# A change to a kernel

A Trainium2 kernel in Tile for eight cores. Each change is traced through the code before it is run; then its result is given, and at the end why.

## The inputs

From the reference program:

~~~python
kernel_name = 'mk_seq_postln_d1_jaxref_r8_88e634'
~~~

The reference program's inputs, by name, type and shape, before any split over the cores:

~~~text
L0_attn_hidden_states: bfloat16 [4, 512, 256]
L0_attn_Wq: bfloat16 [256, 256]
L0_attn_Wk: bfloat16 [256, 256]
L0_attn_Wv: bfloat16 [256, 256]
L0_attn_Wb: bfloat16 [256, 8]
L0_attn_conv_q: bfloat16 [256, 4]
L0_attn_conv_k: bfloat16 [256, 4]
L0_attn_conv_v: bfloat16 [256, 4]
L0_attn_norm_w: bfloat16 [32]
L0_attn_Wo: bfloat16 [256, 256]
L0_ffn_Wr: bfloat16 [256, 8]
L0_ffn_Wg: bfloat16 [8, 256, 176]
L0_ffn_Wu: bfloat16 [8, 256, 176]
L0_ffn_Wd: bfloat16 [8, 176, 256]
~~~

## The kernel

This version passes the check below.

~~~python
import ml_dtypes
import numpy as np
from concourse import mybir
from concourse.libnrt import ArmIdentity, get_dma_mask_from_physical
BF = mybir.dt.bfloat16
F32 = mybir.dt.float32
U16 = mybir.dt.uint16
I32 = mybir.dt.int32
ALU = mybir.AluOpType
AX = mybir.AxisListType
ACT = mybir.ActivationFunctionType
POOL = mybir.EngineType.Pool
SP = mybir.EngineType.SP
P = 128
NE, NI = 8, 176
LN_EXP_TABLE, SILU_TABLE = 6, 18
LEVELS = (1, 2, 4, 8, 16)
def input_shard_spec():
    return {"L0_attn_hidden_states": (("core_a", "core_b"), "hbm", None)}
class Peer:
    def __init__(self, arm, rank, table):
        src = arm.pa
        dst = table[src.node_id, arm.logical - arm.logical % 8 + rank]
        assert dst.rid == src.rid
        self.to = dict(
            pid=dst.pnc,
            routing_id=dst.rid,
            dma_engine_mask=get_dma_mask_from_physical(src.phys, dst.phys),
        )
        self.n_in = bin(get_dma_mask_from_physical(dst.phys, src.phys)).count("1")
def core_table():
    arms = [ArmIdentity(k, n=512) for k in range(512)]
    return {(a.pa.node_id, a.logical): a.pa for a in arms}
def constants():
    i = np.arange(32)[:, None]
    j = np.arange(32)[None, :]
    def level(s):
        return (i // (2 * s) == j // (2 * s)) & (i // s % 2 == 1) & (j // s % 2 == 0)
    four = lambda m: np.tile(m.astype(np.float32), (4, 1))
    cols = {"i32": four(i == j), "ident": np.eye(P), "bd": np.kron(np.eye(4), np.ones((32, 32))) / 32.0}
    cols["ones"] = np.ones((P, 1))
    cols["m1"] = four(level(1))
    for s in LEVELS[1:]:
        cols[f"m{s}"] = four(level(s).T | (i == j))
    cols["below"] = four(i > j)
    cols["causal_t"] = four(i <= j)
    sel = np.zeros((P, NE * NI))
    for e in range(NE):
        sel[e, e * NI : (e + 1) * NI] = -0.5
    cols["esel"] = sel
    at, off = {}, 0
    for k, v in cols.items():
        at[k] = (off, v.shape[1])
        off += v.shape[1]
    return np.concatenate(list(cols.values()), axis=1).astype(ml_dtypes.bfloat16), at
def kernel(tc, ins, outs):
    nc = tc.nc
    table = core_table()
    ins = {k.removeprefix("L0_"): v for k, v in ins.items()}
    x, out = ins["attn_hidden_states"], outs[0]
    pe, dve, act, pool, sp = nc.tensor, nc.vector, nc.scalar, nc.gpsimd, nc.sync
    with (
        tc.sbuf_pool(name="sb", bufs=1) as sb,
        tc.psum_pool(name="ps", bufs=1) as ps_pool,
        tc.manual_schedule(),
    ):
        count = [0]
        def T(name, shape, dtype=BF):
            return sb.tile(list(shape), dtype, name=name)
        def PS(shape, tag, dtype=F32):
            count[0] += 1
            bufs = {"m": 6, "c": 1, "o": 1}[tag]
            return ps_pool.tile(list(shape), dtype, name=f"ps_{tag}_{count[0]}", tag=tag, bufs=bufs)
        def act_table(index):
            act.add_instruction(
                mybir.InstLoadActFuncSet(
                    name=nc.get_next_instruction_name(), ins=[], outs=[], act_func_set_id=index
                )
            )
        cnp, at = constants()
        cdram = nc.inline_tensor(cnp, name="consts")
        cst = T("cst", list(cnp.shape))
        ncst = at["esel"][0]
        def C(name):
            o, n = at[name]
            return cst[:, o : o + n]
        W = {n: T("w" + n, [P, 2, 256]) for n in "kvq"}
        CW = {n: T("cw" + n, [P, 2, 4]) for n in "kvq"}
        xt = T("xt", [P, 2, 256])
        wb = T("wb", [P, 2, 8])
        wo = T("wo", [P, 2, 256])
        nw = T("nw", [P, 1])
        wr = T("wr", [P, 2, 8])
        wg = T("wg", [P, 2, NE * NI])
        wu = T("wu", [P, 2, NE * NI])
        wd = T("wd", [P, 11, 256])
        def load_w(eng, n):
            eng.dma_start(out=W[n][:], in_=ins["attn_W" + n].rearrange("(t p) c -> p t c", p=P))
        def load_cw(eng, n):
            eng.dma_start(out=CW[n][:], in_=ins["attn_conv_" + n].rearrange("(g p) i -> p g i", p=P))
        sp.dma_start(out=xt[:], in_=x[0].rearrange("(t p) d -> p t d", p=P))
        act.dma_start(out=cst[:, :ncst], in_=cdram[:, :ncst])
        load_cw(sp, "k")
        load_w(sp, "k")
        load_w(act, "v")
        load_cw(sp, "q")
        load_w(sp, "q")
        load_cw(sp, "v")
        sp.dma_start(out=wb[:], in_=ins["attn_Wb"].rearrange("(t p) h -> p t h", p=P))
        sp.dma_start(out=wo[:], in_=ins["attn_Wo"].rearrange("(t p) c -> p t c", p=P))
        for q in range(4):
            sp.dma_start(out=nw[32 * q : 32 * q + 32, :], in_=ins["attn_norm_w"].rearrange("(p o) -> p o", o=1))
        sp.dma_start(out=wr[:], in_=ins["ffn_Wr"].rearrange("(t p) h -> p t h", p=P))
        sp.dma_start(out=cst[:, ncst:], in_=cdram[:, ncst:])
        for dst, src in ((wg, "ffn_Wg"), (wu, "ffn_Wu")):
            for t in range(2):
                sp.dma_start(
                    out=dst[:, t, :].rearrange("p (e i) -> p e i", e=NE),
                    in_=ins[src][:, P * t : P * t + P, :].rearrange("e p i -> p e i"),
                )
        sp.dma_start(out=wd[:], in_=ins["ffn_Wd"].rearrange("e i h -> (e i) h").rearrange("(j p) h -> p j h", p=P))
        halo_in = T("halo_in", [P, 6])
        s_in = T("s_in", [P, 64])
        every = T("every", [P, 2, 8, 256])
        warm = T("warm", [P, 512])
        eps = T("eps", [P, 2], F32)
        st = T("st", [P, 2, 5, 2, 64])
        sbd = T("sbd", [P, 16, 2, P])
        cpad = T("cpad", [P, 2, P])
        dve.memset(warm[:], 0.0)
        pool.memset(halo_in[:], 0.0)
        pool.memset(s_in[:], 0.0)
        dve.memset(sbd[:], 0.0)
        act_table(SILU_TABLE)
        quad = lambda t, q: t[32 * q : 32 * q + 32]
        w_ps = PS([P, 512], "o")
        for k in range(40):
            q = k % 4
            pe.matmul(quad(w_ps, q)[:, :256], quad(warm, q)[:, :32], quad(warm, q)[:, :256], start=True, stop=True)
        def spin(n, cols=512):
            w = PS([P, cols], "m")
            for _ in range(n):
                pe.matmul(w[:], warm[:, 0:P], warm[:, :cols], start=True, stop=True)
        def spin_tiles(w, cols):
            for q in range(4):
                pe.matmul(quad(w, q), quad(warm, q)[:, :32], quad(warm, q)[:, :cols], start=True, stop=True)
        ident = C("ident")
        ov = out.rearrange("b (h t p) d -> p t (b h) d", p=P, t=2)
        CG = lambda m, n=16: C(m).unsqueeze(1).to_broadcast([P, n, 32])
        flat = lambda t: t[:].rearrange("p a b -> p (a b)")
        with tc.collective(
            replica_groups=[list(range(8))], shared_outs=[halo_in[:], s_in[:], every[:]], sems=4
        ) as cc:
            diag = T("diag", [P, 3, 2, 4, P])
            def make_diag(eng, jn, g):
                eng.tensor_tensor(
                    out=diag[:, jn, g],
                    in0=ident.unsqueeze(1).to_broadcast([P, 4, P]),
                    in1=CW["kvq"[jn]][:, g, :].unsqueeze(2).to_broadcast([P, 4, P]),
                    op=ALU.mult,
                )
            make_diag(dve, 0, 0)
            make_diag(dve, 0, 1)
            xT = T("xT", [P, 2, 256])
            halo_out = T("halo_out", [P, 6])
            xT_ps = [PS([P, 256], "m", BF) for _ in range(2)]
            for kt in range(2):
                for t in range(2):
                    pe.transpose(xT_ps[kt][:, P * t : P * t + P], xt[:, t, P * kt : P * kt + P], ident)
                act.copy(xT[:, kt, :], xT_ps[kt][:])
            spin(1)
            pool.tensor_copy(halo_out[:].rearrange("p (a b) -> p a b", a=2), xT[:, :, 253:256])
            sem_halo, sem_s, sem_y0, sem_y1 = cc.sems
            def pair_send(dst, src, sem):
                for arm in tc.SwitchCoreId([POOL]):
                    rank = arm.logical % 8
                    peer = Peer(arm, rank ^ 1, table)
                    if rank % 2 == 0:
                        cc.remote_dma(dst[:], src[:], remote_sem=sem, **peer.to)
                    else:
                        cc.wait_inc(sem, peer.n_in, acquire=[dst[:]])
            pair_send(halo_in, halo_out, sem_halo)
            pr = T("pr", [P, 6, 260])
            halo_ps = PS([P, 6, 3], "c")
            wb_rep = T("wb_rep", [P, 2, 8, 32])
            nd = T("nd", [P, 16, 64])
            M1 = T("M1", [P, 16, 32])
            def project(jn):
                pss = [PS([P, 256], "m") for _ in range(2)]
                for g in range(2):
                    for kt in range(2):
                        pe.matmul(
                            pss[g][:], W["kvq"[jn]][:, kt, P * g : P * g + P], xT[:, kt, :], start=kt == 0, stop=kt == 1
                        )
                act.copy(pr[:, 2 * jn, 3:259], pss[0][:])
                (act.copy if jn == 1 else dve.tensor_copy)(pr[:, 2 * jn + 1, 3:259], pss[1][:])
            by_hg = lambda t: t.rearrange("p (c h) i -> p h c i", h=2)
            tok = lambda t: t.rearrange("p h (c i) -> p h c i", i=32)
            def convolve(jn, dst, first=lambda: None):
                ps = PS([P, 2, 256], "m")
                for i in (3, 2, 1, 0):
                    for g in range(2):
                        pe.matmul(
                            ps[:, g, :], diag[:, jn, g, i, :], pr[:, 2 * jn + g, i : i + 256],
                            start=i == 3 and g == 0, stop=i == 0, skip_group_check=True,
                        )
                    if i == 3:
                        first()
                act.activation(by_hg(dst), tok(ps[:]), ACT.Silu)
            kq = T("kq", [P, 16, 64])
            vT = T("vT", [P, 16, 32])
            kT, qT = kq[:, :, 0:32], kq[:, :, 32:64]
            project(0)
            project(2)
            make_diag(pool, 2, 1)
            pool.memset(eps[:, 0:1], 32 * 1e-5 * 1e-6)
            pool.memset(eps[:, 1:2], 1e-5)
            pool.memset(cpad[:], 0.0)
            def halo():
                for jn in range(3):
                    for g in range(2):
                        for kt in range(2):
                            pe.matmul(
                                halo_ps[:, 2 * jn + g, :],
                                W["kvq"[jn]][:, kt, P * g : P * g + P],
                                halo_in[:, 3 * kt : 3 * kt + 3],
                                start=kt == 0,
                                stop=kt == 1,
                            )
                dve.tensor_copy(pr[:, :, 0:3], halo_ps[:])
            act.copy(wb_rep[:], wb[:].unsqueeze(3).to_broadcast([P, 2, 8, 32]))
            convolve(0, kT, halo)
            make_diag(dve, 2, 0)
            ksq = T("ksq", [P, 16, 32])
            dve.tensor_tensor(out=ksq[:], in0=kT, in1=kT, op=ALU.mult)
            beta_ps = PS([P, 2, 256], "m")
            for g in range(2):
                for kt in range(2):
                    pe.matmul(
                        beta_ps[:, g, :],
                        wb_rep[:, kt, 4 * g : 4 * g + 4, :].rearrange("p h r -> p (h r)"),
                        xT[:, kt, :],
                        start=kt == 0,
                        stop=kt == 1,
                    )
            bs = T("bs", [P, 2, 256])
            act.activation(bs[:], beta_ps[:], ACT.Tanh, scale=0.5)
            bt = T("bt", [P, 16, 32])
            dve.transpose(by_hg(bt[:]), tok(bs[:]))
            make_diag(pool, 1, 0)
            make_diag(pool, 1, 1)
            convolve(2, qT)
            HALF = [[(g, q) for g in range(8 * h, 8 * h + 8) for q in range(4)] for h in range(2)]
            over = lambda t, h: t[:, 8 * h : 8 * h + 8].unsqueeze(2).to_broadcast([P, 8, 32])
            hs_ = [slice(0, 8), slice(8, 16)]
            pool.tensor_copy(M1[:], CG("i32"))
            pool.tensor_copy(nd[:].rearrange("p g (a j) -> p (g a) j", a=2), CG("i32", 32))
            n_ps = PS([P, 16], "c")
            for g, q in HALF[0] + HALF[1]:
                pe.matmul(
                    quad(n_ps, q)[:, g : g + 1], quad(ksq, q)[:, g, :], quad(C("ones"), q), start=True, stop=True
                )
            project(1)
            a_ps = []
            for h in range(2):
                a = PS([P, 8, 64], "m")
                for g, q in HALF[h]:
                    pe.matmul(
                        quad(a, q)[:, g - 8 * h, :], quad(kq, q)[:, g, 0:32], quad(kq, q)[:, g, :], start=True, stop=True
                    )
                a_ps.append(a)
            ne = T("ne", [P, 16], F32)
            kr = T("kr", [P, 16], F32)
            nbeta = T("nbeta", [P, 16], F32)
            bp = T("bp", [P, 16], F32)
            yb = T("yb", [P, 16], I32)
            y0 = T("y0", [P, 16], F32)
            pk = T("pk", [P, 16, 64])
            pkb = T("pkb", [P, 16, 64])
            na = T("na", [P, 16, 32])
            vp = T("vp", [P, 16, 32])
            ptr = T("ptr", [P, 16, 32])
            E = T("E", [P, 16, 32])
            dve.tensor_scalar(out=ne[:], in0=n_ps[:], scalar1=1e-6, scalar2=None, op0=ALU.add)
            dve.tensor_scalar(out=nbeta[:], in0=bt[:, :, 0], scalar1=1.0, scalar2=-0.5, op0=ALU.add, op1=ALU.mult)
            dve.reciprocal(kr[:], ne[:])
            dve.tensor_scalar(out=yb[:], in0=ne[:].bitcast(I32), scalar1=1, scalar2=None, op0=ALU.logical_shift_right)
            dve.tensor_tensor(out=bp[:], in0=nbeta[:], in1=kr[:], op=ALU.mult)
            dve.tensor_scalar(
                out=y0[:].bitcast(I32), in0=yb[:], scalar1=-1, scalar2=0x5F3759DF, op0=ALU.mult, op1=ALU.add
            )
            convolve(1, vT[:])
            for k in range(2):
                t1, t2, t3, y1 = (T(f"nt{k}{m}", [P, 16], F32) for m in "abcd")
                pool.tensor_tensor(out=t1[:], in0=y0[:], in1=y0[:], op=ALU.mult)
                pool.tensor_tensor(out=t2[:], in0=t1[:], in1=ne[:], op=ALU.mult)
                pool.tensor_scalar(out=t3[:], in0=t2[:], scalar1=-0.5, scalar2=1.5, op0=ALU.mult, op1=ALU.add)
                pool.tensor_tensor(out=y1[:], in0=t3[:], in1=y0[:], op=ALU.mult)
                y0 = y1
            sk = T("sk", [P, 16], F32)
            pool.tensor_tensor(out=sk[:], in0=y0[:], in1=nbeta[:], op=ALU.mult)
            qsq = T("qsq", [P, 16, 32])
            bdq = T("bdq", [P, P])
            wos = T("wos", [P, 2, 256])
            nwf = T("nwf", [P, 1], F32)
            identf = T("identf", [P, P], F32)
            wrf = T("wrf", [P, 2, 8], F32)
            wsv = T("wsv", [P, 16, 32])
            mt = T("mt", [P, 16, 32])
            qt = T("qt", [P, 16, 32])
            l_ps = [PS([P, 8, 64], "m") for _ in range(2)]
            xt_ps = [PS([P, 8, 32], "m") for _ in range(2)]
            sem = lambda n: [tc.alloc_semaphore(f"{n}{h}") for h in range(2)]
            made, kept, turned = sem("made"), sem("kept"), sem("turned")
            masked, copied = tc.alloc_semaphore("masked"), tc.alloc_semaphore("copied")
            packed = tc.alloc_semaphore("packed")
            done = {(packed, 6): [pk, vp, pkb, kq, vT, bp, sk, ptr, cst], (masked, 4): [na, M1, *a_ps], (copied, 2): [ptr, *a_ps]}
            for h in range(2):
                done[(made[h], 7)] = [nd, E, l_ps[h], xt_ps[h]]
                done[(kept[h], 6)] = [nd, l_ps[h], wsv, pkb, pk]
                done[(turned[h], 7)] = [E, xt_ps[h], l_ps[h], wsv, nd, na, M1, bp, cst]
            with tc.tile_critical(name="levels", done=done):
                with pe.Fori(0, 7) as i:
                    for h in range(2):
                        pe.wait_ge(turned[h], i + 1)
                        pe.wait_ge(kept[h], i)
                        for g, q in HALF[h]:
                            pe.matmul(
                                quad(xt_ps[h], q)[:, g - 8 * h, :], quad(nd, q)[:, g, 0:32], quad(E, q)[:, g, :],
                                start=True, stop=True,
                            )
                        for g, q in HALF[h]:
                            mm = pe.matmul(
                                quad(l_ps[h], q)[:, g - 8 * h, :], quad(E, q)[:, g, :], quad(nd, q)[:, g, :],
                                start=True, stop=True,
                            )
                        mm.then_inc(made[h], 1)
                for h in range(2):
                    dve.tensor_tensor(
                        out=na[:, hs_[h]], in0=a_ps[h][:, :, 0:32], in1=over(bp, h), op=ALU.mult
                    ).then_inc(masked, 1)
                    act.wait_ge(masked, h + 1)
                    act.copy(ptr[:, hs_[h]], a_ps[h][:, :, 32:64]).then_inc(copied, 1)
                for h in range(2):
                    dve.wait_ge(masked, h + 1)
                    dve.copy_predicated(
                        M1[:, hs_[h]], CG("m1", 8).bitcast(U16), na[:, hs_[h]]
                    ).then_inc(masked, 1)
                for h in range(2):
                    dve.wait_ge(masked, h + 3)
                    dve.transpose(E[:, hs_[h]], M1[:, hs_[h]])
                    dve.copy_predicated(
                        nd[:, hs_[h], 0:32], CG("below", 8).bitcast(U16), na[:, hs_[h]]
                    ).then_inc(turned[h], 1)
                pool.wait_ge(packed, 1)
                for h in range(2):
                    pool.tensor_tensor(
                        out=pkb[:, hs_[h], 32:64], in0=pk[:, hs_[h], 0:32], in1=over(bp, h), op=ALU.mult
                    )
                pool.wait_ge(packed, 2)
                for h in range(2):
                    pool.tensor_tensor(
                        out=pkb[:, hs_[h], 0:32], in0=vp[:, hs_[h]], in1=over(sk, h), op=ALU.mult
                    ).then_inc(packed, 1)
                pool.wait_ge(copied, 2)
                for h in range(2):
                    pool.tensor_tensor(
                        out=pk[:, hs_[h], 32:64], in0=ptr[:, hs_[h]], in1=CG("causal_t", 8), op=ALU.mult
                    ).then_inc(packed, 1)
                for k in range(6):
                    for h in range(2):
                        s_ = hs_[h]
                        n_part, d_part = l_ps[h][:, :, 0:32], l_ps[h][:, :, 32:64]
                        dve.wait_ge(made[h], k + 1)
                        act.wait_ge(made[h], k + 1)
                        if k < 4:
                            e = dve.tensor_tensor(out=E[:, s_], in0=xt_ps[h][:], in1=CG(f"m{2 << k}", 8), op=ALU.mult)
                        elif k == 4:
                            e = dve.tensor_copy(E[:, s_], xt_ps[h][:])
                        else:
                            e = dve.tensor_copy(E[:, s_], d_part)
                        if k < 3:
                            n = act.copy(nd[:, s_, :], l_ps[h][:])
                        elif k == 3:
                            n = act.copy(nd[:, s_, 0:32], d_part)
                        elif k == 4:
                            act.wait_ge(packed, h + 3)
                            n = act.copy(nd[:, s_, :], pkb[:, s_, :])
                        else:
                            act.wait_ge(packed, h + 5)
                            n = act.copy(nd[:, s_, :], pk[:, s_, :])
                            if h == 0:
                                e = dve.tensor_copy(wsv[:, s_], n_part)
                            else:
                                e.then_inc(turned[h], 1)
                                act.wait_ge(turned[h], 7)
                                n = act.copy(wsv[:, s_], n_part)
                                e = None
                        if e is not None:
                            e.then_inc(turned[h], 1)
                        n.then_inc(kept[h], 1)
                    if k == 0:
                        dve.transpose(pk[:, :, 0:32], kT).then_inc(packed, 1)
                    elif k == 1:
                        dve.transpose(vp[:], vT[:]).then_inc(packed, 1)
            for h in range(2):
                act.copy(mt[:, hs_[h]], l_ps[h][:, :, 0:32])
            for seg in range(2):
                pool.memset(st[:, seg, 0, :, 0:32], 0.0)
                pool.tensor_copy(st[:, seg, 0, :, 32:64], CG("i32", 2))
            pool.tensor_tensor(out=qsq[:], in0=qT, in1=qT, op=ALU.mult)
            pool.tensor_scalar(out=bdq[:], in0=C("bd"), scalar1=32 * 32 * 1e-5, scalar2=None, op0=ALU.mult)
            pool.tensor_scalar(out=nwf[:], in0=nw[:], scalar1=-1.0, scalar2=None, op0=ALU.mult)
            pool.tensor_copy(identf[:], ident)
            pool.tensor_scalar(out=wrf[:], in0=wr[:], scalar1=0.5, scalar2=None, op0=ALU.mult)
            s_ps = [PS([P, 2, 64], "c"), PS([P, 2, 64], "m")]
            o_ps = PS([P, 16, 32], "o")
            for seg in range(2):
                for q in range(4):
                    pe.matmul(
                        quad(s_ps[seg], q)[:], quad(C("i32"), q), quad(st, q)[:, seg, 0],
                        start=True, stop=False, skip_group_check=True,
                    )
            def own_part(c):
                for hg in range(2):
                    g = 2 * c + hg
                    for q in range(4):
                        pe.matmul(
                            quad(o_ps, q)[:, g, :], quad(wsv, q)[:, g, :], quad(pk, q)[:, g, 32:64],
                            start=g == 0, stop=False, skip_group_check=True,
                        )
            def spread(h, qs):
                for q in qs:
                    dve.tensor_copy(
                        quad(sbd, q)[:, hs_[h], :, 32 * q : 32 * q + 32],
                        quad(st, q)[:, h, 0:4].rearrange("p c h (s v) -> p (c h) s v", s=2),
                    )
            for k in range(4):
                for seg in range(2):
                    for hg in range(2):
                        g = 8 * seg + 2 * k + hg
                        for q in range(4):
                            pe.matmul(
                                quad(s_ps[seg], q)[:, hg, :], quad(mt, q)[:, g, :], quad(st, q)[:, seg, k, hg, :],
                                start=False, stop=False, skip_group_check=True,
                            )
                        for q in range(4):
                            pe.matmul(
                                quad(s_ps[seg], q)[:, hg, 0:32], quad(pk, q)[:, g, 0:32], quad(wsv, q)[:, g, :],
                                start=False, stop=False, skip_group_check=True,
                            )
                dve.tensor_copy(st[:, 0, k + 1], s_ps[0][:])
                act.copy(st[:, 1, k + 1], s_ps[1][:])
                own_part(k)
                own_part(4 + k)
                if k < 2:
                    dve.tensor_tensor(out=qt[:, hs_[k]], in0=l_ps[k][:, :, 32:64], in1=qT[:, hs_[k]], op=ALU.add)
                if k == 2:
                    spread(0, (0, 1))
            phiT = T("phiT", [P, 2, 2, 32])
            s_out = T("s_out", [P, 64])
            s_mid = T("s_mid", [P, 64])
            def compose(seg, state, dst):
                for hg in range(2):
                    for q in range(4):
                        pe.matmul(
                            quad(s_ps[seg], q)[:, hg, 0:32], quad(phiT, q)[:, seg, hg, :], state(q, hg),
                            start=False, stop=True, skip_group_check=True,
                        )
                dve.tensor_copy(dst[:].rearrange("p (h v) -> p h v", h=2), s_ps[seg][:, :, 0:32])
            dve.transpose(phiT[:, 1], st[:, 1, 4, :, 32:64])
            spread(0, (2, 3))
            compose(1, lambda q, hg: quad(st, q)[:, 0, 4, hg, 0:32], s_out)
            pair_send(s_in, s_out, sem_s)
            pool.tensor_scalar(out=wos[:], in0=wo[:], scalar1=nwf[:], scalar2=None, op0=ALU.mult)
            spread(1, range(4))
            dve.transpose(phiT[:, 0], st[:, 0, 4, :, 32:64])
            act_table(LN_EXP_TABLE)
            qh = T("qh", [P, 16, 32])
            qh_ps = [PS([P, 8, 32], "m") for _ in range(2)]
            a_out = [PS([P, 256], "m") for _ in range(2)]
            r_ps = [PS([P, 256], "m") for _ in range(2)]
            f = lambda t, h: t[:, hs_[h]].rearrange("p g i -> p (g i)")
            for h in range(2):
                for g in range(8 * h, 8 * h + 8):
                    pe.matmul(qh_ps[h][:, g - 8 * h, :], sbd[:, g, 1, :], qt[:, g, :], start=True, stop=True)
                    pe.matmul(o_ps[:, g, :], sbd[:, g, 0, :], qt[:, g, :], start=False, stop=False, skip_group_check=True)
                act.copy(qh[:, hs_[h]], qh_ps[h][:])
            for h in range(2):
                pe.matmul(r_ps[h][:], bdq[:], f(qsq, h), start=True, stop=False)
                pe.matmul(a_out[h][:], ident, xt[:, h, :], start=True, stop=False)
            on = T("on", [P, 2, 256])
            osq = T("osq", [P, 16, 32])
            rl = [T(f"rl{h}", [P, 256], F32) for h in range(2)]
            rr = [T(f"rr{h}", [P, 256]) for h in range(2)]
            compose(0, lambda q, hg: quad(s_in, q)[:, 32 * hg : 32 * hg + 32], s_mid)
            for h in range(2):
                r = lambda t, q, hg: quad(t, q)[:, hs_[h], :].rearrange("p (c h) i -> p h c i", h=2)[:, hg]
                for hg in range(2):
                    for q in range(4):
                        pe.matmul(
                            r(o_ps, q, hg), quad((s_in, s_mid)[h], q)[:, 32 * hg : 32 * hg + 32], r(qh, q, hg),
                            start=False, stop=h == 1 and hg == 1, skip_group_check=True,
                        )
                act.activation(osq[:, hs_[h]], o_ps[:, hs_[h]], ACT.Square)
            spin(1)
            for h in range(2):
                pe.matmul(r_ps[h][:], C("bd"), f(osq, h), start=False, stop=True)
            spin(2)
            def normalize(h):
                act.activation(rl[h][:], r_ps[h][:], ACT.Ln, bias=eps[:, 0:1])
                act.activation(rr[h][:], rl[h][:], ACT.Exp, scale=-0.5)
                dve.tensor_tensor(
                    out=tok(on[:])[:, :, 4 * h : 4 * h + 4],
                    in0=o_ps[:, hs_[h]].rearrange("p (c h) i -> p h c i", h=2),
                    in1=rr[h][:].rearrange("p (c h i) -> p h c i", h=2, i=32),
                    op=ALU.mult,
                )
                for hg in range(2):
                    pe.matmul(a_out[h][:], on[:, hg, P * h : P * h + P], wos[:, hg, :], start=False, stop=hg == 1)
            x1 = T("x1", [P, 2, 256], F32)
            x1b = T("x1b", [P, 2, 256])
            x1T = T("x1T", [P, 2, 256])
            x1Tf = T("x1Tf", [P, 2, 256], F32)
            x1T_ps = [PS([P, 2, P], "m") for _ in range(2)]
            class Norm:
                def __init__(self, src, dst, name):
                    self.src, self.dst = src, dst
                    self.stats = T(f"{name}_st", [P, 6], F32)
                    self.mv = T(f"{name}_mv", [P, 2], F32)
                    self.ve = T(f"{name}_ve", [P, 1], F32)
                    self.rs = T(f"{name}_rs", [P, 1], F32)
                def collect(self):
                    dve.bn_stats(self.stats[:], self.src)
                def scale(self):
                    dve.bn_aggr(self.mv[:], self.stats[:])
                    act.activation(self.ve[:], self.mv[:, 1:2], ACT.Ln, bias=eps[:, 1:2])
                    act.activation(self.rs[:], self.ve[:], ACT.Exp, scale=-0.5)
                def apply(self):
                    dve.tensor_scalar(
                        out=self.dst, in0=self.src, scalar1=self.mv[:, 0:1], scalar2=self.rs[:],
                        op0=ALU.subtract, op1=ALU.mult,
                    )
            ln1 = [Norm(a_out[t][:], x1[:, t, :], f"ln1{t}") for t in range(2)]
            normalize(0)
            spin(1)
            ln1[0].collect()
            normalize(1)
            spin(3)
            ln1[0].scale()
            ln1[1].collect()
            ln1[1].scale()
            for t in range(2):
                ln1[t].apply()
                for kt in range(2):
                    pe.transpose(x1T_ps[t][:, kt, :], x1[:, t, P * kt : P * kt + P], identf[:])
                pool.tensor_copy(x1b[:, t, :], x1[:, t, :])
                spin(1)
            act_table(SILU_TABLE)
            for t in range(2):
                act.copy(x1T[:, :, P * t : P * t + P], x1T_ps[t][:])
            for t in range(2):
                dve.tensor_copy(x1Tf[:, :, P * t : P * t + P], x1T_ps[t][:])
            y_ps = PS([P, 2, 256], "o")
            hs = T("hs", [P, 11, 256])
            sg = T("sg", [P, 11, 256])
            cb = T("cb", [P, 11, 256])
            esel = C("esel")
            g_ps, u_ps, c_ps = {}, {}, {}
            span = lambda j0: range(j0, min(j0 + 2, 11))
            def gates(j0):
                g_ps[j0] = PS([P, 2, 256], "m")
                u_ps[j0] = PS([P, 2, 256], "m")
                for ps, w in ((g_ps[j0], wg), (u_ps[j0], wu)):
                    for j in span(j0):
                        for kt in range(2):
                            pe.matmul(
                                ps[:, j - j0, :], w[:, kt, P * j : P * j + P], x1T[:, kt, :], start=kt == 0, stop=kt == 1
                            )
                js = slice(j0, j0 + len(span(j0)))
                act.activation(sg[:, js, :], g_ps[j0][:, : len(span(j0)), :], ACT.Silu)
            def hidden(j0):
                js, n = slice(j0, j0 + len(span(j0))), len(span(j0))
                c_ps = PS([P, 2, 256], "m")
                for j in span(j0):
                    pe.matmul(c_ps[:, j - j0, :], esel[:, P * j : P * j + P], cT[:], start=True, stop=True)
                act.copy(cb[:, js, :], c_ps[:, :n, :])
                dve.tensor_tensor(out=sg[:, js, :], in0=sg[:, js, :], in1=u_ps[j0][:, :n, :], op=ALU.mult)
                dve.tensor_tensor(out=hs[:, js, :], in0=sg[:, js, :], in1=cb[:, js, :], op=ALU.mult)
            def down(j0):
                for j in span(j0):
                    for t in range(2):
                        pe.matmul(
                            y_ps[:, t, :], hs[:, j, P * t : P * t + P], wd[:, j, :],
                            start=False, stop=j == 10, skip_group_check=True,
                        )
            gates(0)
            l_ps = PS([P, 2, 8], "c")
            for t in range(2):
                for kt in range(2):
                    pe.matmul(l_ps[:, t, :], x1Tf[:, kt, P * t : P * t + P], wrf[:, kt, :], start=kt == 0, stop=kt == 1)
            top = T("top", [P, 2, 8], F32)
            mid = T("mid", [P, 2, 1], F32)
            th = T("th", [P, 2, 8], F32)
            sel = T("sel", [P, 2, 8], F32)
            for t in range(2):
                dve.max(top[:, t, :], l_ps[:, t, :])
            dve.tensor_tensor(out=mid[:], in0=top[:, :, 0:1], in1=top[:, :, 1:2], op=ALU.add)
            dve.tensor_tensor(out=sel[:], in0=l_ps[:], in1=top[:, :, 1:2].to_broadcast([P, 2, 8]), op=ALU.is_ge)
            for t in range(2):
                act.activation(th[:, t, :], l_ps[:, t, :], ACT.Tanh, bias=mid[:, t, :], scale=-2.0)
            dve.scalar_tensor_tensor(
                out=cpad[:, :, 0:8], in0=th[:], scalar=1.0, in1=sel[:], op0=ALU.subtract, op1=ALU.mult
            )
            gates(2)
            for t in range(2):
                pe.matmul(y_ps[:, t, :], ident, x1b[:, t, :], start=t == 0, stop=False, skip_group_check=True)
            cT_ps = PS([P, 256], "c", BF)
            for t in range(2):
                pe.transpose(cT_ps[:, P * t : P * t + P], cpad[:, t, :], ident)
            cT = T("cT", [P, 256])
            dve.tensor_copy(cT[:], cT_ps[:])
            hidden(0)
            for j0 in range(4, 12, 2):
                gates(j0)
                hidden(j0 - 2)
                down(j0 - 4)
            hidden(10)
            down(8)
            act_table(LN_EXP_TABLE)
            down(10)
            ln2 = [Norm(y_ps[:, t, :], every[:, t, 0, :], f"ln2{t}") for t in range(2)]
            ln2[0].collect()
            ln2[0].scale()
            ln2[1].collect()
            ln2[1].scale()
            ln2[0].apply()
            ln2[1].apply()
            for arm in tc.SwitchCoreId([POOL, SP]):
                rank = arm.logical % 8
                if rank:
                    peer = Peer(arm, 0, table)
                    for t, sem in ((0, sem_y0), (1, sem_y1)):
                        cc.remote_dma(every[:, t, rank, :], every[:, t, 0, :], remote_sem=sem, **peer.to)
                else:
                    n = sum(Peer(arm, m, table).n_in for m in range(1, 8))
                    for t, sem in ((0, sem_y0), (1, sem_y1)):
                        cc.wait_inc(sem, n, acquire=[every[:, t, 1:8, :]])
                        sp.dma_start(out=ov[:, t], in_=every[:, t])
~~~

## The check

Each version is built for the chip and then run in the instruction-level simulator with its race detector on. The run must end, and the outputs must be finite and agree with the reference within bounds. A version can fail by a data race, a semaphore race, a deadlock, NaN or inf, wrong values, a read of memory that it has not written, or a refusal by the build. The simulator fills memory that was never written with NaN and refuses most reads of bytes that still belong to an earlier tile. Tile gives a tile its slot at its first write; tiles of one tag take their slots in the order in which the code first writes them, while other ready work may be reordered; a deadlock over slots is found when the kernel is built.

## Change 1, to the kernel above

~~~diff
--- before.py
+++ after.py
@@ -134,9 +134,9 @@
         act_table(SILU_TABLE)
         quad = lambda t, q: t[32 * q : 32 * q + 32]
         w_ps = PS([P, 512], "o")
-        for k in range(40):
+        for k in range(48):
             q = k % 4
-            pe.matmul(quad(w_ps, q)[:, :256], quad(warm, q)[:, :32], quad(warm, q)[:, :256], start=True, stop=True)
+            pe.matmul(quad(w_ps, q)[:, :208], quad(warm, q)[:, :32], quad(warm, q)[:, :208], start=True, stop=True)
         def spin(n, cols=512):
             w = PS([P, cols], "m")
             for _ in range(n):
@@ -185,8 +185,8 @@
             wb_rep = T("wb_rep", [P, 2, 8, 32])
             nd = T("nd", [P, 16, 64])
             M1 = T("M1", [P, 16, 32])
-            def project(jn):
-                pss = [PS([P, 256], "m") for _ in range(2)]
+            def project(jn, pss=None):
+                pss = pss or [PS([P, 256], "m") for _ in range(2)]
                 for g in range(2):
                     for kt in range(2):
                         pe.matmul(
@@ -196,8 +196,8 @@
                 (act.copy if jn == 1 else dve.tensor_copy)(pr[:, 2 * jn + 1, 3:259], pss[1][:])
             by_hg = lambda t: t.rearrange("p (c h) i -> p h c i", h=2)
             tok = lambda t: t.rearrange("p h (c i) -> p h c i", i=32)
-            def convolve(jn, dst, first=lambda: None):
-                ps = PS([P, 2, 256], "m")
+            def convolve(jn, dst, first=lambda: None, tag="m"):
+                ps = PS([P, 2, 256], tag)
                 for i in (3, 2, 1, 0):
                     for g in range(2):
                         pe.matmul(
@@ -260,7 +260,7 @@
                 pe.matmul(
                     quad(n_ps, q)[:, g : g + 1], quad(ksq, q)[:, g, :], quad(C("ones"), q), start=True, stop=True
                 )
-            project(1)
+            v_ps = [PS([P, 256], "m") for _ in range(2)]
             a_ps = []
             for h in range(2):
                 a = PS([P, 8, 64], "m")
@@ -269,6 +269,7 @@
                         quad(a, q)[:, g - 8 * h, :], quad(kq, q)[:, g, 0:32], quad(kq, q)[:, g, :], start=True, stop=True
                     )
                 a_ps.append(a)
+            project(1, v_ps)
             ne = T("ne", [P, 16], F32)
             kr = T("kr", [P, 16], F32)
             nbeta = T("nbeta", [P, 16], F32)
@@ -289,7 +290,7 @@
             dve.tensor_scalar(
                 out=y0[:].bitcast(I32), in0=yb[:], scalar1=-1, scalar2=0x5F3759DF, op0=ALU.mult, op1=ALU.add
             )
-            convolve(1, vT[:])
+            convolve(1, vT[:], tag="o")
             for k in range(2):
                 t1, t2, t3, y1 = (T(f"nt{k}{m}", [P, 16], F32) for m in "abcd")
                 pool.tensor_tensor(out=t1[:], in0=y0[:], in1=y0[:], op=ALU.mult)
@@ -429,9 +430,9 @@
                             quad(o_ps, q)[:, g, :], quad(wsv, q)[:, g, :], quad(pk, q)[:, g, 32:64],
                             start=g == 0, stop=False, skip_group_check=True,
                         )
-            def spread(h, qs):
+            def spread(copy, h, qs):
                 for q in qs:
-                    dve.tensor_copy(
+                    copy(
                         quad(sbd, q)[:, hs_[h], :, 32 * q : 32 * q + 32],
                         quad(st, q)[:, h, 0:4].rearrange("p c h (s v) -> p (c h) s v", s=2),
                     )
@@ -456,7 +457,7 @@
                 if k < 2:
                     dve.tensor_tensor(out=qt[:, hs_[k]], in0=l_ps[k][:, :, 32:64], in1=qT[:, hs_[k]], op=ALU.add)
                 if k == 2:
-                    spread(0, (0, 1))
+                    spread(dve.tensor_copy, 0, (0, 1))
             phiT = T("phiT", [P, 2, 2, 32])
             s_out = T("s_out", [P, 64])
             s_mid = T("s_mid", [P, 64])
@@ -468,33 +469,34 @@
                             start=False, stop=True, skip_group_check=True,
                         )
                 dve.tensor_copy(dst[:].rearrange("p (h v) -> p h v", h=2), s_ps[seg][:, :, 0:32])
+            f = lambda t, h: t[:, hs_[h]].rearrange("p g i -> p (g i)")
+            a_out = [PS([P, 256], "m") for _ in range(2)]
+            r_ps = [PS([P, 256], "m")]
+            for h in range(2):
+                pe.matmul(a_out[h][:], ident, xt[:, h, :], start=True, stop=False)
+            pe.matmul(r_ps[0][:], bdq[:], f(qsq, 0), start=True, stop=False)
+            dve.transpose(phiT[:, 0], st[:, 0, 4, :, 32:64])
             dve.transpose(phiT[:, 1], st[:, 1, 4, :, 32:64])
-            spread(0, (2, 3))
+            spread(dve.tensor_copy, 0, (2, 3))
             compose(1, lambda q, hg: quad(st, q)[:, 0, 4, hg, 0:32], s_out)
             pair_send(s_in, s_out, sem_s)
             pool.tensor_scalar(out=wos[:], in0=wo[:], scalar1=nwf[:], scalar2=None, op0=ALU.mult)
-            spread(1, range(4))
-            dve.transpose(phiT[:, 0], st[:, 0, 4, :, 32:64])
-            act_table(LN_EXP_TABLE)
+            spread(act.copy, 1, (0, 1))
+            spread(dve.tensor_copy, 1, (2, 3))
             qh = T("qh", [P, 16, 32])
             qh_ps = [PS([P, 8, 32], "m") for _ in range(2)]
-            a_out = [PS([P, 256], "m") for _ in range(2)]
-            r_ps = [PS([P, 256], "m") for _ in range(2)]
-            f = lambda t, h: t[:, hs_[h]].rearrange("p g i -> p (g i)")
             for h in range(2):
                 for g in range(8 * h, 8 * h + 8):
                     pe.matmul(qh_ps[h][:, g - 8 * h, :], sbd[:, g, 1, :], qt[:, g, :], start=True, stop=True)
                     pe.matmul(o_ps[:, g, :], sbd[:, g, 0, :], qt[:, g, :], start=False, stop=False, skip_group_check=True)
                 act.copy(qh[:, hs_[h]], qh_ps[h][:])
-            for h in range(2):
-                pe.matmul(r_ps[h][:], bdq[:], f(qsq, h), start=True, stop=False)
-                pe.matmul(a_out[h][:], ident, xt[:, h, :], start=True, stop=False)
+            act_table(LN_EXP_TABLE)
             on = T("on", [P, 2, 256])
             osq = T("osq", [P, 16, 32])
             rl = [T(f"rl{h}", [P, 256], F32) for h in range(2)]
             rr = [T(f"rr{h}", [P, 256]) for h in range(2)]
             compose(0, lambda q, hg: quad(s_in, q)[:, 32 * hg : 32 * hg + 32], s_mid)
-            for h in range(2):
+            def correct(h):
                 r = lambda t, q, hg: quad(t, q)[:, hs_[h], :].rearrange("p (c h) i -> p h c i", h=2)[:, hg]
                 for hg in range(2):
                     for q in range(4):
@@ -502,12 +504,17 @@
                             r(o_ps, q, hg), quad((s_in, s_mid)[h], q)[:, 32 * hg : 32 * hg + 32], r(qh, q, hg),
                             start=False, stop=h == 1 and hg == 1, skip_group_check=True,
                         )
-                act.activation(osq[:, hs_[h]], o_ps[:, hs_[h]], ACT.Square)
-            spin(1)
+                dve.tensor_tensor(out=osq[:, hs_[h]], in0=o_ps[:, hs_[h]], in1=o_ps[:, hs_[h]], op=ALU.mult)
+            correct(0)
+            r_ps.append(PS([P, 256], "m"))
+            pe.matmul(r_ps[1][:], bdq[:], f(qsq, 1), start=True, stop=False)
+            correct(1)
+            idle = PS([P, 256], "c")
+            def spin(n):
+                for _ in range(n):
+                    pe.matmul(idle[:], warm[:, 0:P], warm[:, :256], start=True, stop=True)
             for h in range(2):
                 pe.matmul(r_ps[h][:], C("bd"), f(osq, h), start=False, stop=True)
-            spin(2)
-            def normalize(h):
                 act.activation(rl[h][:], r_ps[h][:], ACT.Ln, bias=eps[:, 0:1])
                 act.activation(rr[h][:], rl[h][:], ACT.Exp, scale=-0.5)
                 dve.tensor_tensor(
@@ -516,8 +523,11 @@
                     in1=rr[h][:].rearrange("p (c h i) -> p h c i", h=2, i=32),
                     op=ALU.mult,
                 )
+            spin(4)
+            for h in range(2):
                 for hg in range(2):
                     pe.matmul(a_out[h][:], on[:, hg, P * h : P * h + P], wos[:, hg, :], start=False, stop=hg == 1)
+            spin(6)
             x1 = T("x1", [P, 2, 256], F32)
             x1b = T("x1b", [P, 2, 256])
             x1T = T("x1T", [P, 2, 256])
@@ -542,25 +552,19 @@
                         op0=ALU.subtract, op1=ALU.mult,
                     )
             ln1 = [Norm(a_out[t][:], x1[:, t, :], f"ln1{t}") for t in range(2)]
-            normalize(0)
-            spin(1)
-            ln1[0].collect()
-            normalize(1)
-            spin(3)
-            ln1[0].scale()
-            ln1[1].collect()
-            ln1[1].scale()
+            for t in range(2):
+                ln1[t].collect()
+                ln1[t].scale()
+            act_table(SILU_TABLE)
             for t in range(2):
                 ln1[t].apply()
                 for kt in range(2):
                     pe.transpose(x1T_ps[t][:, kt, :], x1[:, t, P * kt : P * kt + P], identf[:])
                 pool.tensor_copy(x1b[:, t, :], x1[:, t, :])
-                spin(1)
-            act_table(SILU_TABLE)
-            for t in range(2):
-                act.copy(x1T[:, :, P * t : P * t + P], x1T_ps[t][:])
-            for t in range(2):
-                dve.tensor_copy(x1Tf[:, :, P * t : P * t + P], x1T_ps[t][:])
+            spin(2)
+            for t in range(2):
+                dve.tensor_copy(x1T[:, :, P * t : P * t + P], x1T_ps[t][:])
+                act.copy(x1Tf[:, :, P * t : P * t + P], x1T_ps[t][:])
             y_ps = PS([P, 2, 256], "o")
             hs = T("hs", [P, 11, 256])
             sg = T("sg", [P, 11, 256])
@@ -581,19 +585,18 @@
                 act.activation(sg[:, js, :], g_ps[j0][:, : len(span(j0)), :], ACT.Silu)
             def hidden(j0):
                 js, n = slice(j0, j0 + len(span(j0))), len(span(j0))
-                c_ps = PS([P, 2, 256], "m")
+                c_ps = PS([P, 2, 256], "c")
                 for j in span(j0):
                     pe.matmul(c_ps[:, j - j0, :], esel[:, P * j : P * j + P], cT[:], start=True, stop=True)
                 act.copy(cb[:, js, :], c_ps[:, :n, :])
                 dve.tensor_tensor(out=sg[:, js, :], in0=sg[:, js, :], in1=u_ps[j0][:, :n, :], op=ALU.mult)
                 dve.tensor_tensor(out=hs[:, js, :], in0=sg[:, js, :], in1=cb[:, js, :], op=ALU.mult)
-            def down(j0):
+            def down(t, j0):
                 for j in span(j0):
-                    for t in range(2):
-                        pe.matmul(
-                            y_ps[:, t, :], hs[:, j, P * t : P * t + P], wd[:, j, :],
-                            start=False, stop=j == 10, skip_group_check=True,
-                        )
+                    pe.matmul(
+                        y_ps[:, t, :], hs[:, j, P * t : P * t + P], wd[:, j, :],
+                        start=False, stop=j == 10, skip_group_check=True,
+                    )
             gates(0)
             l_ps = PS([P, 2, 8], "c")
             for t in range(2):
@@ -615,27 +618,33 @@
             gates(2)
             for t in range(2):
                 pe.matmul(y_ps[:, t, :], ident, x1b[:, t, :], start=t == 0, stop=False, skip_group_check=True)
+            gates(4)
             cT_ps = PS([P, 256], "c", BF)
             for t in range(2):
                 pe.transpose(cT_ps[:, P * t : P * t + P], cpad[:, t, :], ident)
             cT = T("cT", [P, 256])
             dve.tensor_copy(cT[:], cT_ps[:])
             hidden(0)
-            for j0 in range(4, 12, 2):
+            for j0 in range(6, 12, 2):
                 gates(j0)
-                hidden(j0 - 2)
-                down(j0 - 4)
+                hidden(j0 - 4)
+                down(0, j0 - 6)
+            hidden(8)
+            down(0, 6)
             hidden(10)
-            down(8)
+            down(1, 0)
+            down(1, 2)
+            down(0, 8)
             act_table(LN_EXP_TABLE)
-            down(10)
+            down(1, 4)
+            down(0, 10)
+            for j0 in (6, 8, 10):
+                down(1, j0)
             ln2 = [Norm(y_ps[:, t, :], every[:, t, 0, :], f"ln2{t}") for t in range(2)]
-            ln2[0].collect()
-            ln2[0].scale()
-            ln2[1].collect()
-            ln2[1].scale()
-            ln2[0].apply()
-            ln2[1].apply()
+            for t in range(2):
+                ln2[t].collect()
+                ln2[t].scale()
+                ln2[t].apply()
             for arm in tc.SwitchCoreId([POOL, SP]):
                 rank = arm.logical % 8
                 if rank:
~~~

### Trace

1. The hunks in order.
   - Warm-up: 48 matmuls of 208 columns into `w_ps`, tag "o".
   - `project` takes optional banks. `convolve` takes a tag.
   - `v_ps` is made before `a_ps`, but `project(1, v_ps)` is issued after the `a_ps` matmuls. `convolve(1)` moves to tag "o".
   - `spread` takes a copy function; part of `spread(1, ...)` moves to ScalarE.
   - `a_out` and `r_ps[0]` are opened before `compose(1)`. Both `phiT` transposes come early. `LN_EXP_TABLE` loads later.
   - `correct(h)` replaces the loop, and `osq` moves from an ACT Square to `dve.tensor_tensor`. `r_ps[1]` is opened between the two corrections.
   - A second `spin` writes `idle`, tag "c".
   - The layer-norm order changes, and the `x1T` and `x1Tf` copies swap engines.
   - `c_ps` in `hidden` moves to "c", `down` is split by t, `gates(4)` comes earlier, and the `ln2` order changes.

2. Warm-up. `k` runs 0..47 and `q` cycles 0..3, so quadrants of `w_ps` get columns 0..207 from `warm`, which `dve.memset(warm[:], 0.0)` wrote at 512 columns. Nothing reads `w_ps`. This closes.

3. Does `v_ps` disturb slot order? A slot is taken at first write, so the order is a0, a1, v0, v1. The v banks are read by `act.copy(pr[:, 2 * jn, 3:259], pss[0][:])` and its partner before the critical section, so they free. Then l0, l1, xt0, xt1 join a0 and a1, which the section still reads: six of six. No wait there depends on a later release. `pss or [...]` sees a non-empty list.

4. `convolve(1)` on "o" needs [P,2,256] fp32, which is 2 KiB, one bank. `w_ps` ends with its last matmul, and the Silu activation reads the new tile before `o_ps` is first written in `own_part(0)`. The first matmul has `start` at i=3, g=0 and clears the bank's bits; g=1 then overwrites, and later taps add. The order 3, 2, 1, 0 is unchanged, so no partial sum is lost.

5. Tag "m" around the scan. `s_ps[1]`, `a_out[0]`, `a_out[1]` and `r_ps[0]` are four live tiles. `l_ps` is finished by the `mt` copies, the section and the two `qt` adds at k=0 and k=1, all earlier than the new openings. `qh_ps[0]` and `qh_ps[1]` make six. `r_ps[1]` is the seventh, but `s_ps[1]` ends at the copy in `compose(1)`, well before. `qh_ps` ends at the `qh` copies, before `x1T_ps` needs two. No cycle over slots appears.

6. Are early operands ready? `qsq` and `bdq` are made on Pool before the scan, and `xt` is loaded at the start. `phiT[:, 0]` reads `st[:, 0, 4]`, written at k=3 by `dve.tensor_copy(st[:, 0, k + 1], s_ps[0][:])`. `spread(act.copy, 1, (0, 1))` copies SBUF to SBUF in matching quadrants. The off-diagonal zeros come from the memset of `sbd`. All have writers ahead of them.

7. The `osq` line: `dve.tensor_tensor(out=osq[:, hs_[h]], in0=o_ps[:, hs_[h]], in1=o_ps[:, hs_[h]], op=ALU.mult)`. Where are the inputs? `o_ps = PS([P, 16, 32], "o")` is PSUM, so both tensor inputs are PSUM. The Trainium skill's PSUM page says that a VectorE instruction may take at most one tensor input from PSUM, and that given two, the chip reads the second as zeros with no error. The exceptions are pointer scalars and the match-load pairs; a multiply is neither. The earlier ACT Square had one input, and the other VectorE lines seen, such as `in0=sg..., in1=u_ps...` and `in0=l_ps[:], in1=top...`, have at most one PSUM input each. This operand pair is therefore illegal. Enforced, it stops the build; modelled as zeros, `osq` becomes 0.

8. What would zeros do? `r_ps[h]` would hold only the `bdq` times `qsq` term, a scaled epsilon. `rr = exp(-0.5*ln(...))` would then be far too large, and the normalised `on` would be wrong but finite. The printed code does not show which way the builder acts.

9. `correct(0)` and `correct(1)`: the second adds into `o_ps` in the same bank that VectorE reads for `osq` of half 0. Both touch one tile, so Tile orders them. `r_ps[1]` is started by its own `bdq` matmul before the `C("bd")` matmul adds. No race.

10. `idle` on "c" takes the bank after `s_ps[0]`, whose last reader is the copy in `compose(0)`. `spin` is redefined with 256 columns and no second argument; the later calls are `spin(4)`, `spin(6)` and `spin(2)`. The next "c" tile is the router's `l_ps`, first written after them. It closes.

11. Tables. `LN_EXP_TABLE` now precedes the Ln and Exp uses and follows only copies. `SILU_TABLE` follows both `scale()` calls. The final `LN_EXP_TABLE` follows the last Silu and Tanh.

12. Feed-forward. `gates(0)`, `gates(2)` and `gates(4)` take six "m" tiles. `gates(6)` needs two, and each g tile frees at its Silu. `hidden(0)` has also freed u0. "c" goes l_ps, `cT_ps`, then each `c_ps`, each read before the next first write. `cT` is written before `hidden(0)`.

13. `down` coverage. t=0 gets 0, 2, 4 in the loop, then 6, 8, 10. t=1 gets 0, 2, 4, then 6, 8, 10. Each `hs` block is made earlier: `hidden` runs 0, 2, 4, 6, 8, 10, and `down(0, 4)` at j0=10 follows `hidden(6)`. The `start` at t=0 precedes all of these adds in the bank, so every one of 11 blocks is summed once per half.

14. `ln2` reads `y_ps` after all `down` calls. `every[:, t, 0, :]` is written by `apply` before the sends, whose semaphores are unchanged.

15. Weighing: the slots, tables and sums close. The one fault is the pair of PSUM inputs in `osq`, met on every schedule. A refusal by the builder would come before any run and is the likeliest form; wrong finite values would follow if the second input reads as zeros. A pass is possible only if neither the builder nor the simulator enforces this rule. The forecast is a refusal at build.

Verdict before the run: the build refuses it (chance of passing: 20 in 100).

### Result

The version was refused by the build.

~~~text
AssertionError: tensor_tensor: in0 and in1 cannot both be in PSUM; an instruction reads at most one non-scalar input from PSUM (copy one to SBUF first)
~~~

## Trying a fix

Step 7 found this fault. The message's tensor_tensor is the `osq` line in `correct(h)`, whose in0 and in1 are both the PSUM tile `o_ps`. A repair must square with at most one PSUM input; ScalarE's `ACT.Square` does so without a staging tile. No other printed line shares the slip.

~~~diff
--- before.py
+++ after.py
@@ -505,5 +505,5 @@
                             start=False, stop=h == 1 and hg == 1, skip_group_check=True,
                         )
-                dve.tensor_tensor(out=osq[:, hs_[h]], in0=o_ps[:, hs_[h]], in1=o_ps[:, hs_[h]], op=ALU.mult)
+                act.activation(osq[:, hs_[h]], o_ps[:, hs_[h]], ACT.Square)
             correct(0)
             r_ps.append(PS([P, 256], "m"))
~~~

The activation reads `o_ps` once, so the refused operand pair is gone. The passing kernel ran the same Square under `LN_EXP_TABLE`, and the line adds no tile. Tag "m" still peaks at six, and `idle` waits only for the earlier read in `compose(0)`. The risk left is a slot or ordering fault elsewhere in the large change that the refusal hid; the counts point to a pass. Chance of passing: 88 in 100.

The patched version passed the check.

The run confirms that the one-input Square removes the refusal and that nothing it hid fails the check; the patched version was not run on a chip. The patch cures the fault for the check. It gives up the move of `osq` to VectorE, so both squares are back in ScalarE's queue. A copy of `o_ps` to SBUF before the multiply could keep that move. The patched version is the rest of change 1 without that move; no run tested its hunks one at a time.

## Why change 1 failed

The deciding rule is on the Trainium skill's page on PSUM: a VectorE instruction may take at most one tensor input from PSUM. The builder enforces it on the operands of the instruction, and its refusal of the `osq` line shows that one slice given twice counts as two. Before the change, `act.activation(osq[:, hs_[h]], o_ps[:, hs_[h]], ACT.Square)` squared the same values with a single tensor input.

On a chip. The build refuses this version, so no program exists and nothing reaches a chip.

The trace in hindsight. Step 7 decided it, and it holds. Step 8 left open which way the builder acts; the assertion settles that in favour of a refusal. The wrong values that step 8 describes were not seen in any run. The trace named no second fault, and the patched version showed none in the check.

To carry over. When a VectorE instruction is added or its operands change, as when `ACT.Square` becomes a `tensor_tensor`, trace each tensor input to its pool: at most one may be in PSUM, and the same PSUM slice given twice counts as two. Pointer scalars do not count, nor do the inputs of the match-load pairs.
